# A change to a kernel

A Trainium2 kernel in raw Bass. Each change is traced through the code before it is run; then its result is given, and at the end why.

## The inputs

From the reference program:

~~~python
kernel_name = 'mk_prb_d1_jaxref_r4_01e920'
_drawn_inputs = setup_inputs
def setup_inputs(seed: int=0):
    np.random.seed(seed)
    _w = jnp.asarray
    def _L0_attn_setup():
        import jax, jax.numpy as jnp
        import numpy as np
        B, N, C = (2, 512, 256)
        H = 16
        D = C // H
        key = jax.random.key(seed)
        ks = jax.random.split(key, 5)
        s = 0.02
        return {'x': jax.random.normal(ks[0], (B, N, C), dtype=jnp.float32), 'qkv_w': jax.random.normal(ks[1], (C, 3 * C), dtype=jnp.float32) * s, 'qkv_b': jax.random.normal(ks[2], (3 * C,), dtype=jnp.float32) * s, 'proj_w': jax.random.normal(ks[3], (C, C), dtype=jnp.float32) * s, 'proj_b': jax.random.normal(ks[4], (C,), dtype=jnp.float32) * s}
    _L0_attn_in = _L0_attn_setup()
    def _L0_ffn_setup():
        import jax, jax.numpy as jnp
        import numpy as np
        DIM = 256
        HIDDEN = 768
        SCALE = 1.0 / 127.0
        def _dequant(w_int, dtype):
            return w_int.astype(dtype) * jnp.asarray(SCALE, dtype)
        key = jax.random.key(seed)
        k_x, k_g, k_u, k_d = jax.random.split(key, 4)
        x = jax.random.normal(k_x, (4, 512, DIM), dtype=jnp.float32)
        w_gate = jax.random.randint(k_g, (HIDDEN, DIM), -127, 128, dtype=jnp.int32)
        w_up = jax.random.randint(k_u, (HIDDEN, DIM), -127, 128, dtype=jnp.int32)
        w_down = jax.random.randint(k_d, (DIM, HIDDEN), -127, 128, dtype=jnp.int32)
        return {'x': x, 'w_gate': w_gate, 'w_up': w_up, 'w_down': w_down}
    _L0_ffn_in = _L0_ffn_setup()
    _d = {'L0_attn_x': _L0_attn_in['x'], 'L0_attn_qkv_w': _L0_attn_in['qkv_w'], 'L0_attn_qkv_b': _L0_attn_in['qkv_b'], 'L0_attn_proj_w': _L0_attn_in['proj_w'], 'L0_attn_proj_b': _L0_attn_in['proj_b'], 'L0_ffn_w_gate': _L0_ffn_in['w_gate'], 'L0_ffn_w_up': _L0_ffn_in['w_up'], 'L0_ffn_w_down': _L0_ffn_in['w_down']}
    _x0 = _d['L0_attn_x']
    _d['L0_attn_x'] = jax.random.normal(jax.random.fold_in(jax.random.key(seed), 1), (8, 512, 256), dtype=_x0.dtype)
    del _x0
    return _d
def setup_inputs(seed=0):
    import zlib
    import numpy as np
    out = dict(_drawn_inputs(seed))
    spreads = {}
    factors = {'L0_attn_qkv_w': 64.0,
     'L0_attn_qkv_b': 64.0,
     'L0_attn_proj_w': 64.0,
     'L0_attn_proj_b': 64.0}
    for name, (base, spread) in spreads.items():
        noise = np.random.default_rng([zlib.crc32(name.encode()), seed]).standard_normal(out[name].shape)
        drawn = base * np.exp(spread * noise) if base else spread * noise
        out[name] = jnp.asarray(drawn.astype(out[name].dtype))
    for name, factor in factors.items():
        out[name] = (out[name] * factor).astype(out[name].dtype)
    return out
~~~

## The kernel

This version passes the check below. Parts that the changes do not touch are left out, as marked.

~~~python
from contextlib import ExitStack
import concourse.bass as bass
from concourse import mybir
F32 = mybir.dt.float32
F32R = mybir.dt.float32r
I32 = mybir.dt.int32
ALU = mybir.AluOpType
ACT = mybir.ActivationFunctionType
AX_X = mybir.AxisListType.X
P = 128
ROWS = 8
TOK = 512
NT = TOK // P
C = 256
KC = C // P
HEADS = 16
HD = C // HEADS
HG = 4
NG = HEADS // HG
PAIRS = HEADS // 2
HID = 768
KH = HID // P
STEPS = NG * NT
LEAD = 6
SCALE = float(HD) ** -0.5
QUANT = 1.0 / 127.0
EPS = 1e-5
HALF = 64
STACK = 3 * HD
WITH_MAX = STACK + 2
CHUNK_BANKS = 3
WARM_UP = 8
SPREADS = 4
STACK_LOADS = 4
HIGH_AT = (0, 1)
HIGHS_IN_DRAM = (slice(0, 3, 2), slice(1, 3))
LOW_IN_DRAM = (1, 0)
BUSY_AFTER_LAST = 6
STEADY = [
    (0, 0, "up", 4, 0, (2,)), (0, 0, "gate", 4, 0, (0,)),
    (1, 0, "v", 1, 0, (1, 2)),
    (2, 0, "up", 5, 0, (1,)), (2, 0, "gate", 5, 0, (0,)), (2, 0, "max", 1, 0, (2,)),
    (3, 0, "proj", 0, -1, (2, 1)),
    (4, 0, "q", 0, 1, (0, 2)),
    (5, 0, "k", 0, 1, (1, 0)),
    (6, 0, "proj", 1, -1, (2, 1)), (6, 0, "max", 2, 0, (0,)),
    (7, 0, "q", 1, 1, (2, 0)),
    (8, 0, "k", 1, 1, (1, 2)),
    (9, 0, "down", 0, 0, (0, 1)),
    (10, 0, "down", 1, 0, (1, 2)), (10, 0, "max", 3, 0, (0,)),
    (11, 0, "up", 0, 1, (1,)), (11, 0, "gate", 0, 1, (0,)),
    (12, 0, "up", 1, 1, (2,)), (12, 0, "gate", 1, 1, (1,)),
    (13, 0, "up", 2, 1, (0,)), (13, 0, "gate", 2, 1, (2,)),
    (14, 0, "up", 3, 1, (1,)), (14, 0, "gate", 3, 1, (0,)), (14, 0, "max", 0, 1, (2,)),
    (15, 0, "v", 0, 1, (2, 1)),
]
ENDS = {"up": (0, 1)}
TWELFTHS = 12
TOGETHER = {("up", i): ("gate", i) for i in range(KH)}
IN_PARTS = tuple((kind, i) for kind in ("v", "q", "k", "proj") for i in range(2))
WPREP = ("wgate", "wup", "wdown")
FIRST_IN_ORDER = [
    (0, 0, "xn", 0, 1), (0, 0, "xn", 1, 1), (1, 0, "q", 0, 1), (1, 2, "k", 0, 1),
# ... lines 64 to 72 stand in the diff
    (15, 1, "v", 0, 1), (15, 2, "up", 3, 1),
]
FIRST = [c + ((n % CHUNK_BANKS,),) for n, c in enumerate(FIRST_IN_ORDER)]
def any_chunk(like, kind, i):
    return True
def is_max(like, kind, i):
    return kind == "max"
def in_parts(like, kind, i):
    return like >= 0 and (kind, i) in IN_PARTS
def freed_by_act(like, kind, i):
    return kind in ("v", "up") or like >= 0 and kind in ("q", "k", "proj")
def freed_by_dve(like, kind, i):
    return in_parts(like, kind, i) or kind != "max" and not freed_by_act(like, kind, i)
def first_on_act(like, kind, i):
    return kind == "gate" or like == -1 and kind in ("xn", "q", "k") + WPREP
SPLITS = (("xn", 0), ("xn", 1), ("q", 0), ("k", 0), ("q", 1), ("k", 1))
WHOLE_AT = {item: n % 2 for n, item in enumerate(SPLITS)}
SQUARES_AFTER = (("k", 1), ("up", 0), ("wdown", 2))
DECISION_AFTER = ("v", 0)
STATS_AT = ((8, 1), (9, 1), (9, 2), (10, 1))
AVERAGE_AT = (10, 2)
RESID_AT = ((8, 0), (9, 0))
ROW1_STATS_AT = ((4, 2), (5, 1), (5, 2), (6, 1))
ROW1_AVERAGE_AT = (13, 2)
PROJ_LOW_AT = (12, 0)
TURN_AT = ((13, 1), (14, 1))
ROW1_TURN_AT = ((0, 1), (0, 2))
TOKENS_SPLIT_AT = ((2, 1), (3, 1))
HIGH_DELAY = 5
FIRST_HIGH_DELAY = 2
SLOTS = 3
LEAVE, INVERT, DIVIDE, RETURN, HIGH, LOW = 1, 2, 2, 4, 5, 5
class Row:
    def __init__(self, at, like):
        self.at, self.like = at, like
    def has(self, offset):
        return 0 <= self.like + offset < ROWS
def chunks_of(like):
    if like < 0:
        return FIRST
    return [c for c in STEADY if 0 <= like + c[4] < ROWS and not (like == ROWS and c[2] == "proj")]
def rows_of(engine, step):
    step(Row(-1, -1))
    step(Row(0, 0))
    with engine.Fori(1, ROWS - 2) as b:
        step(Row(b, 1))
    step(Row(ROWS - 2, ROWS - 2))
    step(Row(ROWS - 1, ROWS - 1))
    step(Row(ROWS, ROWS))
def count(row, which, chunk=None, kind=None, index=None):
    like = row.like
    mine = chunks_of(like)
    if chunk is None:
        (chunk,) = [c for c in mine if c[2:4] == (kind, index)]
    total = sum(which(r, *c[2:4]) for r in range(-1, like) for c in chunks_of(r))
    total += sum(which(like, *c[2:4]) for c in mine[:mine.index(chunk) + 1])
    return total + sum(which(0, *c[2:4]) for c in STEADY) * (row.at - like)
def chunk_named(like, kind, index):
    (chunk,) = [c for c in chunks_of(like) if c[2:4] == (kind, index)]
# ... lines 132 to 138 left out
def halved_up_to(row, chunk):
    before = sum(len(halved_of(r)) for r in range(row.like)) + halved_of(row.like).index(chunk) + 1
    return before + len(halved_of(1)) * (row.at - row.like)
def users_before(row, chunk):
    users = []
    for bank in chunk[5]:
        mine = chunks_of(row.like)
        for back in range(row.like + 2):
            r = Row(row.at - back, row.like - back)
            found = [c for c in (chunks_of(r.like) if back else mine[:mine.index(chunk)]) if bank in c[5]]
# ... lines 149 to 152 left out
def build(nc, x, qkv_w, qkv_b, proj_w, proj_b, w_gate, w_up, w_down, out):
# ... lines 154 to 156 left out
    q_spread = nc.dram_tensor("q_spread", [C, 3, TOK], F32, kind="Internal").ap()
    x_turned = nc.dram_tensor("x_turned", [C, TOK], F32, kind="Internal").ap()
    k_spread = nc.dram_tensor("k_spread", [C, 3, TOK], F32, kind="Internal").ap()
    with ExitStack() as ctx:
# ... lines 161 to 164 left out
        def sem(name):
            return ctx.enter_context(nc.semaphore(name))
# ... lines 167 to 176 left out
        xn = sb("xn", [P, NT, C])
# ... lines 178 to 180 left out
        moments = sb("moments", [P, NT, 2])
        rstd = sb("rstd", [P, NT])
        minus_half = sb("minus_half", [P, NT])
        eps = sb("eps", [P, NT])
        xn_t = [sb(f"xn_t{i}", [P, KC, TOK], F32R) for i in "hl"]
        qk_parts = [sb(f"qk_parts{i}", [P, 2, 2, TOK], F32R) for i in range(KC)]
        ot_parts = sb("ot_parts", [P, KC, 2, TOK], F32R)
        q_stack = sb("q_stack", [P, PAIRS, TOK], F32R)
        k_stack = sb("k_stack", [P, PAIRS, TOK], F32R)
        v_ones = sb("v_ones", [P, NT, HEADS, 2 * HD])
        probs = sb("probs", [P, 2, HG, TOK])
        neg_max = sb("neg_max", [P, 2, 2, 2 * NT])
        max_t = [sb(f"max_t{i}", [HG * NT, P], F32R) for i in "hl"]
        low_squares = sb("low_squares", [P, 3])
        all_exact = sb("all_exact", [1, 1], I32)
        o_blocks = sb("o_blocks", [P, TOK // 32, 2 * HD])
        inv_sum = sb("inv_sum", [P, TOK // 32])
        o_norm = sb("o_norm", [P, TOK // 32, 2, HD])
        ot = sb("ot", [P, TOK])
        v_part = sb("v_part", [P, TOK])
        p_part = sb("p_part", [P, KC, TOK])
        gated = sb("gated", [P, 2, TOK])
        hid = sb("hid", [P, 2, TOK])
        hid_t = [sb(f"hid_t{i}", [P, KH, TOK], F32R) for i in "hl"]
        resid = sb("resid", [P, NT, C])
        raw = probs[:, :, :, :].rearrange("p a h n -> p (a h n)")
        raw_qkv = raw[:, 0:KC * 3 * C].rearrange("p (k n) -> p k n", k=KC)
        raw_p = raw[:, KC * 3 * C:KC * 4 * C].rearrange("p (k n) -> p k n", k=KC)
        raw_g = raw[:, KC * 4 * C:KC * 4 * C + KH * C]
        raw_u = v_ones[:, :, :, :].rearrange("p a h n -> p (a h n)")[:, 0:KH * C]
        raw_d = sb("raw_d", [P, KH * C])[:, :]
        whole = raw_d[:, 0:2 * TOK].rearrange("p (a n) -> p a n", a=2)
        w_last = raw_d[:, 2 * TOK:2 * TOK + C]
        st_bank = ps("st_bank", [P, 2, TOK])
        s_bank = ps("s_bank", [P, 2, TOK])
        o_bank = ps("o_bank", [P, TOK])
        dense = ps("dense", [P, CHUNK_BANKS, TOK])
        w_in = [sem(f"w_in_{n}") for n in ("qkv", "p", "g", "u", "d")]
        qk_bias_in = sem("qk_bias_in")
        v_bias_in = sem("v_bias_in")
        v_bias_wide = sem("v_bias_wide")
        v_bias_projected = sem("v_bias_projected")
        p_bias_ready = sem("p_bias_ready")
        bias_in = sem("bias_in")
        x0_in = [sem(f"x0_in{i}") for i in range(2)]
        x_in = sem("x_in")
# ... lines 227 to 232 stand in the diff
        ident_ready = sem("ident_ready")
        const_pool = sem("const_pool")
        ones_ready = sem("ones_ready")
        v_ones_ready = sem("v_ones_ready")
        w_high = sem("w_high")
        w_low = sem("w_low")
        w_float = sem("w_float")
        w_down_float = sem("w_down_float")
        w_p_low = sem("w_p_low")
        squares_done = sem("squares_done")
        squares_sum = sem("squares_sum")
        exact_known = sem("exact_known")
        st_done = sem("st_done")
        exp_done = sem("exp_done")
        s_done = sem("s_done")
        max_done = sem("max_done")
        pv_done = sem("pv_done")
        o_left = sem("o_left")
        inv_done = sem("inv_done")
        even_divided = sem("even_divided")
        odd_divided = sem("odd_divided")
        ot_done = sem("ot_done")
        ot_high = sem("ot_high")
        ot_low0 = sem("ot_low0")
        ot_low1 = sem("ot_low1")
        last_left = sem("last_left")
        last_inv = sem("last_inv")
        last_divided = sem("last_divided")
        last_ot = sem("last_ot")
        w_last_in = sem("w_last_in")
        last_projected = sem("last_projected")
        last_added = sem("last_added")
        dense_done = sem("dense_done")
        act_done = sem("act_done")
        act_free = sem("act_free")
        dve_free = sem("dve_free")
        split_high = sem("split_high")
        split_low = sem("split_low")
        max_high = sem("max_high")
        max_low = sem("max_low")
        hid_product = sem("hid_product")
        hid_high = sem("hid_high")
        hid_low = sem("hid_low")
        half_made = sem("half_made")
        stats_done = sem("stats_done")
        moments_done = sem("moments_done")
# ... lines 279 to 287 left out
        def left_at(row, step, slot, delay, groups=range(NG)):
# ... lines 289 to 291 left out
            for g in groups:
                for back in (0, 1):
                    r = Row(row.at - back, row.like - back)
                    if r.has(0) and SLOTS * (NT * (g + 1) - STEPS * back) == at:
# ... lines 296 to 304 left out
        def wait_freed(engine, row, chunk, bank=None):
            if chunk[2] == "max":
                engine.wait_ge(max_low, count(row, is_max, chunk))
            elif freed_by_act(row.like, *chunk[2:4]) and (not in_parts(row.like, *chunk[2:4]) or bank == chunk[5][0]):
                engine.wait_ge(act_free, count(row, freed_by_act, chunk))
            else:
                engine.wait_ge(dve_free, count(row, freed_by_dve, chunk))
# ... lines 312 to 315 left out
        def splits_at(row, step, slot):
            if row.like == -1:
                return []
            items = [("xn", n) for n in range(KC) if (step, slot) == TOKENS_SPLIT_AT[n] and row.has(0) and row.has(1)]
            if slot == 1:
                items += [c[2:4] for c in chunks_at(row, step - 1, 0) if c[2:4] in SPLITS]
            return [(item, len(SPLITS) * row.at + SPLITS.index(item)) for item in items]
        def gates_at(row, step, slot):
            if row.like == -1:
                return [c for c in chunks_at(row, step, slot) if c[2] == "gate"]
            return [c for c in chunks_at(row, step, 0) if c[2] == "gate" and slot == 2]
        def ups_first(row, step, slot):
            ups = [c[3] for c in chunks_at(row, step, slot) if c[2] == "up"]
            return [c for c in chunks_of(row.like) if c[2] == "gate" and c[3] in ups]
        def hidden_at(row, step, slot):
            found = []
            for back in (1, 0):
                r = Row(row.at - back, row.like - back)
                if -1 <= r.like <= ROWS:
                    before = SLOTS * (STEPS * back + step) + slot - (FIRST_HIGH_DELAY if r.like < 0 else HIGH_DELAY)
                    found += [(r, c) for c in chunks_of(r.like) if c[2] == "up" and SLOTS * c[0] + c[1] == before]
            return found
        def number(row, kind, index):
            return count(row, lambda like, k, i: k == kind, kind=kind, index=index)
# ... lines 340 to 353 left out
        def measured_at(row, step, slot):
            if row.like == -1 and (step, slot) in ROW1_STATS_AT:
                return ROW1_STATS_AT.index((step, slot)), 1
            if row.has(0) and row.has(2) and (step, slot) in STATS_AT:
                return STATS_AT.index((step, slot)), row.at + 2
            return None
        def turned_at(row, step, slot):
            if row.like == 0 and (step, slot) in ROW1_TURN_AT:
                return ROW1_TURN_AT.index((step, slot)), 1
            if row.has(0) and row.has(2) and (step, slot) in TURN_AT:
                return TURN_AT.index((step, slot)), row.at + 2
            return None
        def averaged_at(row, step, slot):
            if row.like == -1 and (step, slot) == ROW1_AVERAGE_AT:
                return 1
            if row.has(0) and row.has(2) and (step, slot) == AVERAGE_AT:
                return row.at + 2
            return None
        def weight_place(kind, i):
            w = {"wgate": w_g, "wup": w_u, "wdown": w_d}[kind]
            if kind == "wdown":
                return w, (slice(None), slice(2 * i, 2 * i + 2), slice(None))
            return w, (slice(None), slice(None), slice(C * i, C * (i + 1)))
        @block.sync
        def _(sp):
            def load_x(at):
                for q in range(NT):
                    sp.dma_start(xn[32 * q:32 * (q + 1), :, :], x_blocks[at, q]).then_inc(x_in, 16)
            def turn(at):
                sp.wait_ge(turn_done, KC * at)
                places = x_turned.rearrange("(b r) (q n) -> q r b n", r=32, q=NT)
                for q in range(NT):
                    sp.dma_start(places[q], xn[32 * q:32 * (q + 1), :, :].rearrange("p t c -> p (t c)").rearrange(
                        "p (b n) -> p b n", n=P)).then_inc(turned_out, 16)
                sp.wait_ge(turned_out, 16 * NT * at)
                sp.dma_start(xn_wide, x_turned.rearrange("(k p) n -> p k n", p=P)).then_inc(turned_in, 16)
            def raw_weight(n, dst, src):
                sp.dma_start(dst, src).then_inc(w_in[n], 16)
            def spread_heads(row, kind, i):
                to, which = (q_spread, 0) if kind == "q" else (k_spread, 1)
                mine = to[P * i:P * (i + 1)]
                if row.like == -1:
                    sp.wait_ge(act_done, count(row, first_on_act, kind=kind, index=i))
                else:
                    sp.wait_ge(split_high, len(SPLITS) * row.at + SPLITS.index((kind, i)) + 1)
                high = qk_parts[i][:, which, HIGH_AT[which], :].bitcast(F32)
                sp.dma_start(mine[:, HIGHS_IN_DRAM[which]],
                             high.unsqueeze(1).broadcast_to([P, 2, TOK])).then_inc(spread[i], 16)
                if row.like == -1:
                    sp.wait_ge(dve_free, count(row, freed_by_dve, kind=kind, index=i))
                else:
                    sp.wait_ge(split_low, len(SPLITS) * row.at + SPLITS.index((kind, i)) + 1)
                sp.dma_start(mine[:, LOW_IN_DRAM[which]],
                             qk_parts[i][:, which, 1 - HIGH_AT[which], :].bitcast(F32)).then_inc(spread[i], 16)
            def load_later_weights():
                raw_weight(4, raw_d.bitcast(I32).rearrange("p (k n) -> p k n", n=HID),
                           w_down.rearrange("(k p) n -> p k n", p=P))
                raw_weight(1, raw_p, proj_w.rearrange("(k p) n -> p k n", p=P))
                sp.dma_start(v_bias[:, :], qkv_b[2 * C:3 * C].rearrange("(k p) -> p k", p=P),
                             allow_slow_non_contiguous=True).then_inc(v_bias_in, 16)
                sp.dma_start(p_bias[:, :], proj_b.partition_broadcast(P)).then_inc(bias_in, 16)
            def heads_spread(row, i):
                if row.like >= 0:
# ... lines 417 to 425 stand in the diff
                        both = parts[P * (g // 2):P * (g // 2 + 1)].rearrange("(p r e d) a n -> r e (d a) p n", p=2, r=2,
                                                                             e=2)[:, g % 2]
# ... lines 428 to 433 stand in the diff
                for part in range(2):
                    at = STACK + part
                    sp.dma_start(q_stack[at:at + HALF + 1:HALF, 2 * g:2 * g + 2].bitcast(F32),
                                 max_t[part][:, :].bitcast(F32)).then_inc(max_in[g], 16)
            def store(row, half):
                tiles = slice(half * NT // 2, (half + 1) * NT // 2)
                sp.wait_ge(bias_in, 16)
                sp.wait_ge(projected, KC * (row.at - 1) + half + 1)
                sp.dma_start(out_rows[row.at - 1, :, tiles], resid[:, tiles, :]).then_inc(out_done[half], 16)
            def load_resid(row, half):
                tiles = slice(half * NT // 2, (half + 1) * NT // 2)
                if row.has(-1):
                    sp.wait_ge(bias_in, 16)
                    sp.wait_ge(out_done[half], 16 * row.at)
                sp.dma_start(resid[:, tiles, :], x_rows[row.at, :, tiles]).then_inc(resid_in[half], 16)
            def step(row):
                if row.like == -1:
                    for half in range(2):
                        tiles = slice(half * NT // 2, (half + 1) * NT // 2)
                        sp.dma_start(xn[:, tiles, :], x_rows[0, :, tiles]).then_inc(x0_in[half], 16)
                    sp.dma_start(qk_bias[:, :], qkv_b[0:2 * C].rearrange("(k p) -> p k", p=P),
                                 allow_slow_non_contiguous=True).then_inc(qk_bias_in, 16)
                    raw_weight(0, raw_qkv, qkv_w.rearrange("(k p) n -> p k n", p=P))
                    raw_weight(2, raw_g.bitcast(I32).rearrange("p (k n) -> p k n", n=C),
                               w_gate.rearrange("(k p) n -> p k n", p=P))
                    raw_weight(3, raw_u.bitcast(I32).rearrange("p (k n) -> p k n", n=C),
                               w_up.rearrange("(k p) n -> p k n", p=P))
# ... lines 461 to 470 stand in the diff
                if row.has(0):
                    load_max(row, 1)
                if row.has(0) and row.has(-1):
                    store(row, 0)
                if row.has(1):
                    spread_heads(row, "q", 0)
                if row.has(0):
# ... lines 478 to 489 stand in the diff
                if row.has(0):
                    load_resid(row, 1)
                if row.has(1):
                    spread_heads(row, "q", 1)
                if row.has(1):
                    spread_heads(row, "k", 1)
                    load_stack(row, 1)
                if row.has(1):
                    heads_spread(row, 1)
                if row.has(0):
                    load_max(row, 3)
                if row.like == -1:
                    load_stack(row, 2)
                    load_stack(row, 3)
                    load_max(row, 0)
                elif row.has(1):
                    load_stack(row, 2)
                    load_max(row, 0)
                    if row.has(2):
                        turn(row.at + 2)
                    load_stack(row, 3)
                if row.like == ROWS:
                    for tiles in (slice(0, 2), slice(2, 3), slice(3, 4)):
                        sp.wait_ge(last_added, tiles.stop)
                        sp.dma_start(out_rows[row.at - 1, :, tiles],
                                     resid[:, tiles, :]).then_inc(out_done[tiles.start // 2], 16)
                    sp.wait_ge(out_done[0], 16 * ROWS)
                    sp.wait_ge(out_done[1], 16 * (ROWS + 1))
            rows_of(sp, step)
        @block.gpsimd
        def _(pool):
            nc.gpsimd.memset(ident[:, :], 0.0).then_inc(ident_zero, 1)
            pool.wait_ge(ident_zero, 1)
            nc.gpsimd.affine_select(out=ident[:, :], in_=ident[:, :], compare_op=ALU.not_equal, fill=1.0, base=0,
                                    pattern=[[-1, P]], channel_multiplier=1).then_inc(ident_ready, 1)
            nc.gpsimd.memset(minus_half[:, :], -0.5)
            nc.gpsimd.memset(eps[:, :], EPS).then_inc(const_pool, 1)
            nc.gpsimd.memset(k_stack[:, :, :].bitcast(F32), 1.0).then_inc(ones_ready, 1)
            pool.wait_ge(const_pool, 1)
            def deviation(number):
                pool.wait_ge(moments_done, NT * (number + 1))
                nc.gpsimd.tensor_tensor(rstd[:, :], moments[:, :, 1], eps[:, :], ALU.add).then_inc(var_done, 1)
                pool.wait_ge(var_done, number + 1)
                nc.gpsimd.tensor_tensor(rstd[:, :], rstd[:, :], minus_half[:, :], ALU.pow).then_inc(rstd_done, 1)
            def normalise(row, number):
                pool.wait_ge(const_pool, 1)
                pool.wait_ge(rstd_done, number + 1)
                if row.like >= 0:
                    pool.wait_ge(split_low, len(SPLITS) * row.at + SPLITS.index(("xn", 1)) + 1)
                for t in range(NT):
                    nc.gpsimd.tensor_scalar(xn_blocks[:, :, t, :], xn[:, t, :].rearrange("p (b r) -> p b r", r=32), moments[:, t, 0:1], rstd[:, t:t + 1],
                                            ALU.subtract, ALU.mult).then_inc(xn_done, 1)
            def hidden_product(row, chunk):
                m = chunk[3]
                (up,) = [c for c in chunks_of(row.like) if c[2:4] == ("up", m)]
                wait_freed(pool, row, up)
# ... lines 546 to 548 left out
            def hidden_low(row, chunk):
                m = chunk[3]
                pool.wait_ge(hid_high, number(row, "up", m))
                nc.gpsimd.tensor_tensor(hid_t[1][:, m, :], gated[:, m % 2, :], hid_t[0][:, m, :].bitcast(F32),
                                        ALU.subtract).then_inc(hid_low, 1)
            def split_into_low(item, n):
                kind, i = item
                pool.wait_ge(split_high, n + 1)
                if kind == "xn":
                    both, high, low = xn_wide[:, i, :], xn_t[0][:, i, :], xn_t[1][:, i, :]
                else:
                    both = whole[:, WHOLE_AT[kind, i], :]
                    which = 0 if kind == "q" else 1
                    high, low = (qk_parts[i][:, which, at, :] for at in (HIGH_AT[which], 1 - HIGH_AT[which]))
                nc.gpsimd.tensor_tensor(low, both, high.bitcast(F32), ALU.subtract).then_inc(split_low, 1)
# ... lines 564 to 570 left out
            def add_projection(row, chunk):
                i = chunk[3]
                pool.wait_ge(act_free, count(row, freed_by_act, chunk))
                pool.wait_ge(dve_free, count(row, freed_by_dve, chunk))
                both = resid[:, 2 * i:2 * i + 2, :]
                nc.gpsimd.tensor_tensor(both, p_part[:, i, :].rearrange("p (t c) -> p t c", t=2), both, ALU.add
# ... lines 577 to 582 left out
            def step(row):
                if row.like == -1:
                    deviation(0)
                    pool.wait_ge(dense_done, count(row, any_chunk, kind="wup", index=2))
                    nc.gpsimd.memset(v_ones[:, :, :, :], 1.0).then_inc(v_ones_ready, 1)
                for s in range(STEPS):
                    for slot in range(SLOTS):
# ... lines 590 to 596 left out
                        if row.has(0) and (s, slot) in RESID_AT:
                            half = RESID_AT.index((s, slot))
# ... lines 599 to 614 left out
                        for chunk in gates_at(row, s, slot) if row.has(0) else ups_first(row, s, slot):
# ... lines 616 to 622 left out
        def _(act):
# ... lines 624 to 635 left out
            def take(row, chunk):
                _, _, kind, i, offset, _ = chunk
                bank = halves(dense[:, chunk[5][0], :]) if in_parts(row.like, kind, i) else bank_of(chunk)
                act.wait_ge(dense_done, count(row, any_chunk, chunk))
                if kind in ("q", "k") and row.has(0):
                    n = len(SPLITS) * row.at + SPLITS.index((kind, i))
# ... lines 642 to 645 left out
                elif kind == "xn":
                    nc.scalar.activation(halves(xn_t[0][:, i, :]), bank, ACT.Copy).then_inc(act_done, 1)
                elif kind in ("q", "k"):
# ... lines 649 to 652 left out
                elif kind == "v":
                    if row.has(0):
                        if row.like > 0 or i == 0:
                            act.wait_ge(dve_free, count(Row(row.at - 1 + (i == 0), row.like - 1 + (i == 0)), freed_by_dve,
                                                        kind="v", index=1 - i))
# ... lines 658 to 663 left out
                elif kind == "proj":
# ... lines 665 to 667 left out
                elif kind == "max":
                    places = dense[0:HG * NT, chunk[5][0], 0:P]
                    if count(Row(row.like, row.like), is_max, chunk) > 1:
                        act.wait_ge(max_in[(i - 1) % NG], 32 * (row.at + (1 if i else 0) + offset))
                    nc.scalar.activation(max_t[0][:, :], places, ACT.Copy).then_inc(max_high, 1)
                elif kind == "gate":
# ... lines 674 to 677 left out
                elif kind == "up":
# ... lines 679 to 685 left out
            def split_into_high(row, item, n):
                kind, i = item
                if kind == "xn":
                    act.wait_ge(turned_in, 16 * (row.at + 1))
                    act.wait_ge(dense_done, count(row, any_chunk, kind="gate", index=KH - 1))
                    both, high = xn_wide[:, i, :], xn_t[0][:, i, :]
                else:
                    wait_freed(act, row, chunk_named(row.like, kind, i))
                    both = whole[:, WHOLE_AT[kind, i], :]
# ... lines 695 to 697 left out
                nc.scalar.activation(high, both, ACT.Copy).then_inc(split_high, 1)
            def square_lows(n):
                kind, w = (("wgate", w_g), ("wup", w_u), ("wdown", w_d))[n]
                act.wait_ge(dve_free, count(Row(-1, -1), freed_by_dve, kind=kind, index=2))
# ... lines 702 to 708 left out
            def attention_high(row, g):
                i = g // 2
                act.wait_ge(ot_done, 2 * row.at + i + 1)
                if row.has(-1):
                    act.wait_ge(dense_done, count(row, any_chunk, kind="proj", index=1))
                nc.scalar.activation(ot_parts[:, i, 0, :], ot[:, :], ACT.Copy).then_inc(ot_high, 1)
            def hidden_high(row, chunk):
                m = chunk[3]
                act.wait_ge(hid_product, number(row, "up", m))
                nc.scalar.activation(hid_t[0][:, m, :], gated[:, m % 2, :], ACT.Copy).then_inc(hid_high, 1)
            def step(row):
                if row.like == -1:
                    split_high_of_weights(0, w_qkv[0][:, :, 0:C], raw_qkv[:, :, 0:C])
                for s in range(STEPS):
                    for slot in range(SLOTS):
                        if row.has(0) and slot in (0, 2):
# ... lines 725 to 729 left out
                        for chunk in sorted(chunks_at(row, s, slot), key=lambda c: row.has(0) and c[2] != "max"):
                            if chunk[2] not in ("gate", "down"):
                                take(row, chunk)
                            if row.like == -1 and chunk[2] == "gate":
                                take(row, chunk)
                            if row.like == -1 and chunk[2:4] == ("xn", 1):
                                split_high_of_weights(0, w_qkv[0][:, :, C:3 * C], raw_qkv[:, :, C:3 * C])
                            if row.like == -1 and chunk[2:4] == ("gate", 1):
# ... lines 738 to 740 left out
                            if row.like == -1 and chunk[2:4] in SQUARES_AFTER:
                                square_lows(SQUARES_AFTER.index(chunk[2:4]))
                        if row.has(0):
# ... lines 744 to 749 left out
        def _(dve):
            def statistics(t):
                nc.vector.bn_stats(stats[:, t, :], xn[:, t, :]).then_inc(stats_done, 1)
            def statistics_done(number):
                dve.wait_ge(stats_done, NT * (number + 1))
            def turn_blocks(half, number):
                dve.wait_ge(xn_done, NT * (number + 1))
                n = C // 64
                nc.vector.transpose(xn[:, 2 * half:2 * half + 2, :].rearrange("p t c -> p (t c)"),
                                    xn_blocks[:, n * half:n * (half + 1), :, :].rearrange("p b t r -> p (b t r)")
                                    ).then_inc(turn_done, 1)
            def normalise_first():
                dve.wait_ge(rstd_done, 1)
                for t in range(NT):
                    nc.vector.tensor_scalar(xn[:, t, :], xn[:, t, :], moments[:, t, 0:1], rstd[:, t:t + 1],
# ... lines 765 to 768 left out
            def maxima(row, s, half):
                g, pair, qt, n, ahead = pair_ahead(row, s, half)
                dve.wait_ge(s_done, n + 1)
                nc.vector.tensor_reduce(neg_max[:, g % 2, :, NT * pair + qt], score_bank(row, half)[:, :, :], AX_X,
                                        ALU.max, negate=True).then_inc(max_done, 1)
            def take(row, chunk):
                _, _, kind, i, offset, _ = chunk
                bank = bank_of(chunk)
                if first_on_act(row.like, kind, i):
                    dve.wait_ge(act_done, count(row, first_on_act, chunk))
                else:
                    dve.wait_ge(dense_done, count(row, any_chunk, chunk))
                if kind == "xn":
                    nc.vector.tensor_tensor(halves(xn_t[1][:, i, :]), bank, halves(xn_t[0][:, i, :].bitcast(F32)),
                                            ALU.subtract).then_inc(dve_free, 1)
                elif kind in ("q", "k"):
# ... lines 785 to 790 left out
                elif kind == "gate":
                    part = halves(gated[:, i % 2, :])
                    nc.vector.scalar_tensor_tensor(part, part, 1.0, bank, ALU.add, ALU.mult).then_inc(dve_free, 1)
                elif kind == "down":
                    dve.wait_ge(resid_ready, NT * row.at + 2 * i + 2)
                    both = resid[:, 2 * i:2 * i + 2, :]
                    nc.vector.tensor_tensor(both, bank, both, ALU.add).then_inc(dve_free, 1)
# ... lines 798 to 801 left out
            def split_maxima(row, chunk):
                dve.wait_ge(max_high, count(row, is_max, chunk))
                nc.vector.tensor_tensor(max_t[1][:, :], dense[0:HG * NT, chunk[5][0], 0:P], max_t[0][:, :].bitcast(F32),
                                        ALU.subtract).then_inc(max_low, 1)
            def add_part(row, chunk):
                _, _, kind, i, _, _ = chunk
                part = dense[:, chunk[5][1], :]
                if kind == "proj":
                    dve.wait_ge(dense_done, count(row, any_chunk, chunk))
                    dve.wait_ge(dve_free, count(of_row(row, -1), freed_by_dve, kind="down", index=i))
                    both = resid[:, 2 * i:2 * i + 2, :]
                    nc.vector.tensor_tensor(both, part.rearrange("p (t c) -> p t c", t=2), both, ALU.add
                                            ).then_inc(dve_free, 1)
                    return
                dve.wait_ge(act_free, count(row, freed_by_act, chunk))
# ... lines 817 to 832 left out
            def both_return(row, g):
# ... lines 834 to 838 left out
                elif row.like > 0:
                    dve.wait_ge(ot_low1, row.at)
                nc.vector.transpose(ot[:, :], o_norm[:, :, :, :].rearrange("p b a d -> p (b a d)")).then_inc(ot_done, 1)
            def last_group():
# ... lines 843 to 860 left out
                dve.wait_ge(dve_free, count(Row(ROWS - 1, ROWS - 1), freed_by_dve, kind="down", index=1))
# ... lines 862 to 880 left out
            def prepare(after):
                if after == ("xn", 1):
# ... lines 883 to 885 left out
                elif after == ("k", 0):
                    to_float(3, raw_u)
                elif after == ("wdown", 2):
# ... lines 889 to 891 left out
                elif after == DECISION_AFTER:
# ... lines 893 to 919 left out
                                split_maxima(row, chunk)
                        for chunk in chunks_at(row, s, 0) if slot == 2 else ():
                            if in_parts(row.like, *chunk[2:4]):
                                add_part(row, chunk)
                        if measured and measured[0] == 0:
                            dve.wait_ge(x_in, 16 * NT * measured[1])
                        if measured:
                            statistics(measured[0])
                        if averaged is not None:
                            average()
                        if turned_at(row, s, slot):
                            turn_blocks(*turned_at(row, s, slot))
                        attention_out(row, s, slot)
                        if row.like == -1:
                            for chunk in chunks_at(row, s, slot):
                                if freed_by_dve(-1, *chunk[2:4]):
                                    take(row, chunk)
                                prepare(chunk[2:4])
                        else:
                            for chunk in gates_at(row, s, slot):
                                take(row, chunk)
            rows_of(dve, step)
        @block.tensor
        def _(pe):
            SPLIT = ((0, 0), (1, 0), (0, 1))
            STATIONARY_EXACT = ((0, 0), (0, 1))
            MOVING_EXACT = ((0, 0), (1, 0))
            def scores_t(row, s, half):
                g, kt = s // NT, s % NT
                n = 2 * (STEPS * row.at + s) + half
                pair = 2 * g + half
                if kt == 0 and half == 0:
                    pe.wait_ge(max_in[g], 32 * (row.at + 1))
                if after_scores(row, s - 1):
                    pe.wait_ge(exp_done, n - 1)
                elif after_scores(row, s) and half == 1:
                    pe.wait_ge(max_done, 2 * STEPS * ROWS)
                elif STEPS * row.like + s > 0 or half > 0:
                    pe.wait_ge(exp_done, n)
                else:
                    pe.wait_ge(max_done, 2 * LEAD)
                for r in range(2):
                    rows = slice(HALF * r, HALF * r + WITH_MAX)
                    done = nc.tensor.matmul(transposed_bank(row, s, half)[:, r, :],
                                            k_stack[rows, pair, P * kt:P * (kt + 1)], q_stack[rows, pair, :],
                                            start=True, stop=True, tile_position=(HALF * r, 0))
                done.then_inc(st_done, 1)
# ... lines 967 to 974 stand in the diff
                    pe.wait_ge(max_done, n - 1)
                for r in range(2):
                    rows = slice(HALF * r, HALF * r + STACK)
                    done = nc.tensor.matmul(score_bank(row, half)[:, r, :], q_stack[rows, pair, P * qt:P * (qt + 1)],
                                            k_stack[rows, pair, :], start=True, stop=True, tile_position=(HALF * r, 0))
                done.then_inc(s_done, 1)
            def probs_v(row, s):
                g, kt = (s - 1) % STEPS // NT, (s - 1) % NT
                n = STEPS * row.at + s
                pe.wait_ge(exp_done, 2 * n)
                if s == 1:
                    wait_freed(pe, of_row(row, -1), chunk_named(row.like - 1, "v", 0))
                if s == 1 + NT // 2:
                    wait_freed(pe, row, chunk_named(row.like, "v", 1))
                if kt == 0 and STEPS * row.like + s > 1:
                    pe.wait_ge(o_left, NG * row.at + s // NT)
                for j in range(HG):
                    done = nc.tensor.matmul(o_bank[32 * j:32 * (j + 1), :], v_ones[:, kt, 8 * (g // 2) + 2 * j + g % 2, :],
                                            probs[:, (s - 1) % 2, j, :], start=kt == 0, stop=kt == NT - 1,
                                            tile_position=(0, 32 * j))
                done.then_inc(pv_done, 1)
            def product(bank, stationary, moving, tiles, parts=SPLIT, moving_low=None):
                for n, (a, b) in enumerate(parts):
                    if b == 1 and moving_low is not None:
                        pe.wait_ge(dve_free, moving_low)
                    for k in range(tiles):
                        done = nc.tensor.matmul(bank, stationary(a, k), moving(b, k), start=n == 0 and k == 0,
                                                stop=n == len(parts) - 1 and k == tiles - 1)
                return done
            def terms_in(spec):
                return len(spec[3])
            def half_product(spec, swap, some=slice(None)):
                banks, stationary, moving, terms = spec
                for n, (a, b, k) in list(enumerate(terms))[some]:
                    for r in range(2):
                        h = (r + swap) % 2
                        rows = slice(HALF * r, HALF * (r + 1))
                        done = nc.tensor.matmul(banks[h], stationary(h, a, k)[rows], moving(h, b, k)[rows],
                                                start=swap == 0 and n == 0, stop=swap == 1 and n == len(terms) - 1,
                                                tile_position=(HALF * r, 0))
                return done
            def product_in_parts(row, chunk, part):
                _, _, kind, i, _, _ = chunk
                if kind == "v":
                    terms = [(h, a, b, k) for h in range(2) for a, b in SPLIT for k in range(KC)]
                elif kind == "proj":
                    terms = [(h, a, b, k) for h in range(2) for k in range(KC) for a, b in ((0, 0), (0, 1), (1, 0))]
# ... lines 1022 to 1027 left out
                for at in range(cut) if part == 0 else [cut + part - 1 if kind in ("v", "proj") else cut]:
# ... lines 1029 to 1039 left out
                    for r in range(2):
                        rows = slice(HALF * r, HALF * (r + 1))
# ... lines 1042 to 1050 left out
                        done = nc.tensor.matmul(bank, stationary, moving, start=terms[at] == of_each[h][0],
                                                stop=terms[at] == of_each[h][-1] and (kind in ("v", "proj") or part == 2),
                                                tile_position=(HALF * r, 0))
# ... lines 1054 to 1056 left out
            def terms_of(parts, tiles):
                return [(a, b, k) for a, b in parts for k in range(tiles)]
# ... lines 1059 to 1063 left out
            def chunk_before(row, chunk, exact):
                _, _, kind, i, offset, _ = chunk
                bank = dense[:, chunk[5][0], :]
                if kind == "xn":
# ... lines 1068 to 1070 left out
                if kind in ("q", "k"):
                    if kind == "q" and i == 0:
                        pe.wait_ge(act_done, count(row, first_on_act, kind="xn", index=1))
# ... lines 1074 to 1076 left out
                    low = count(row, freed_by_dve, kind="xn", index=1) if kind == "q" and i == 0 else None
# ... lines 1078 to 1084 left out
                if kind in ("gate", "up"):
                    w = w_g if kind == "gate" else w_u
                    if kind == "gate" and i == 0:
                        pe.wait_ge(dve_free, count(row, freed_by_dve, kind="wup", index=2))
# ... lines 1089 to 1103 left out
            def transposed_rows(bank, i):
                for t in range(NT):
                    done = nc.tensor.transpose(bank[:, tile(t)], xn[:, t, tile(i)], ident[:, :])
                return done
            def chunk_products(row, chunk, exact):
# ... lines 1109 to 1116 left out
                done.then_inc(dense_done, 1)
            def made_together(row, chunk):
                return [chunk] + [c for c in chunks_of(row.like) if c[2:4] == TOGETHER.get(chunk[2:4])]
            def spec_of(row, chunk, exact):
# ... lines 1121 to 1126 left out
                if kind == "up":
# ... lines 1128 to 1141 left out
            def end_product(row, chunk, exact, part):
                if in_parts(row.like, *chunk[2:4]):
                    if part > 0:
                        done = product_in_parts(row, chunk, part)
                    if part == 2:
                        done.then_inc(dense_done, 1)
# ... lines 1148 to 1150 left out
                ahead, behind = (0, of_all) if long_product(chunk) else ENDS[chunk[2]]
                some = (slice(0, ahead), slice(ahead, of_all - behind), slice(of_all - behind, of_all))[part]
# ... lines 1153 to 1157 left out
                if some.stop == of_all:
                    done.then_inc(dense_done, len(made_together(row, chunk)))
# ... lines 1160 to 1192 left out
            def chunks(row, s, slot, exact):
                for chunk in chunks_at(row, s, slot):
                    if row.like == -1 or chunk[2] == "max":
                        chunk_products(row, chunk, exact)
                    if row.like == -1 and chunk[2:4] == ("xn", 1):
# ... lines 1198 to 1207 left out
            def step(row, exact):
                for s in range(STEPS):
# ... lines 1210 to 1216 left out
                    if row.has(0):
# ... lines 1218 to 1224 left out
                    if row.has(0):
# ... lines 1226 to 1236 left out
                    if row.has(0) and not after_scores(row, s):
                        scores_t(row, s, 1)
                    ahead = product_at(row, s + 1)
                    if pair_ahead(row, s, 1):
                        scores(row, s, 1)
                    if ahead:
                        begin_product(row, ahead, exact)
# ... lines 1244 to 1279 left out
~~~

## The check

Each version is built for the chip and then run in the instruction-level simulator with its race detector on. The run must end, and the outputs must be finite and agree with the reference within bounds. A version can fail by a data race, a semaphore race, a deadlock, NaN or inf, wrong values, a read of memory that it has not written, or a refusal by the build. The simulator fills memory that was never written with NaN and refuses most reads of bytes that still belong to an earlier tile.

## Change 1, to the kernel above

~~~diff
--- before.py
+++ after.py
@@ -64,9 +64,8 @@
     (2, 0, "wgate", 0, 1), (2, 0, "wgate", 1, 1), (2, 0, "wgate", 2, 1),
     (3, 0, "wup", 0, 1), (3, 0, "wup", 1, 1), (3, 0, "wup", 2, 1),
     (4, 0, "q", 1, 1), (5, 0, "k", 1, 1),
-    (7, 0, "gate", 0, 1), (8, 0, "up", 0, 1),
-    (10, 2, "gate", 1, 1),
-    (11, 2, "up", 1, 1),
+    (10, 1, "gate", 0, 1), (10, 2, "up", 0, 1),
+    (11, 1, "gate", 1, 1), (11, 2, "up", 1, 1),
     (12, 1, "wdown", 0, 1), (12, 1, "wdown", 1, 1), (12, 2, "gate", 2, 1),
     (13, 1, "wdown", 2, 1), (13, 2, "up", 2, 1),
     (14, 1, "max", 0, 1), (14, 2, "gate", 3, 1),
@@ -227,6 +226,7 @@
         resid_in = [sem(f"resid_in{i}") for i in range(2)]
         spread = [sem(f"spread{i}") for i in range(KC)]
         stack_in = [sem(f"stack_in{g}") for g in range(NG)]
+        first_stack_in = [sem(f"first_stack_in{pair}") for pair in range(2)]
         max_in = [sem(f"max_in{g}") for g in range(NG)]
         out_done = [sem(f"out_done{i}") for i in range(2)]
         ident_zero = sem("ident_zero")
@@ -417,9 +417,7 @@
                     sp.wait_ge(bias_in, 16)
                 sp.wait_ge(spread[i], 16 * SPREADS * (row.at + 2))
             def load_stack(row, g):
-                if row.like == -1:
-                    sp.wait_ge(ones_ready, 1)
-                else:
+                if row.like >= 0:
                     sp.wait_ge(st_done, 2 * STEPS * row.at + 2 * NT * (g + 1))
                 for half in range(2):
                     for stack, parts in ((q_stack, q_spread), (k_stack, k_spread)):
@@ -428,6 +426,15 @@
                         first = HALF * half
                         sp.dma_start(stack[first:first + STACK, 2 * g:2 * g + 2].bitcast(F32),
                                      both[half]).then_inc(stack_in[g], 16)
+            def load_first_stack():
+                sp.wait_ge(ones_ready, 1)
+                for pair in range(2):
+                    for stack, parts in ((q_stack, q_spread), (k_stack, k_spread)):
+                        both = parts[0:P].rearrange("(p r e d) a n -> r e (d a) p n", p=2, r=2, e=2)[:, 0]
+                        for half in range(2):
+                            first = HALF * half
+                            sp.dma_start(stack[first:first + STACK, pair].bitcast(F32),
+                                         both[half][:, pair]).then_inc(first_stack_in[pair], 16)
             def load_max(row, g):
                 sp.wait_ge(bias_in, 16)
                 sp.wait_ge(max_low, count(row, is_max, kind="max", index=g))
@@ -461,10 +468,7 @@
                 if row.like == 0:
                     sp.wait_ge(dense_done, count(Row(-1, -1), any_chunk, kind="wdown", index=2))
                     sp.dma_start(w_last, proj_w[P:2 * P]).then_inc(w_last_in, 16)
-                if row.like == -1:
-                    sp.wait_ge(dense_done, count(row, any_chunk, kind="xn", index=1))
-                    load_x(1)
-                elif row.has(2):
+                if row.has(0) and row.has(2):
                     if row.like == 0:
                         turn(1)
                     load_x(row.at + 2)
@@ -478,12 +482,18 @@
                     load_resid(row, 0)
                 if row.has(1):
                     spread_heads(row, "k", 0)
+                if row.like == -1:
+                    sp.wait_ge(dense_done, count(row, any_chunk, kind="xn", index=1))
+                    load_x(1)
                 if row.has(0):
                     load_max(row, 2)
                 if row.has(0) and row.has(-1):
                     store(row, 1)
                 if row.has(1):
                     heads_spread(row, 0)
+                if row.like == -1:
+                    load_first_stack()
+                elif row.has(1):
                     load_stack(row, 0)
                 if row.like == -1:
                     load_later_weights()
@@ -967,8 +977,11 @@
             def scores(row, s, half):
                 g, p, qt, n, ahead = pair_ahead(row, s, half)
                 pair = 2 * g + p
-                if p == 0 and qt == 0:
-                    pe.wait_ge(stack_in[g], 16 * STACK_LOADS * (row.at + ahead + 1))
+                if g == 0 and row.like == -1:
+                    if qt == 0:
+                        pe.wait_ge(first_stack_in[p], 16 * STACK_LOADS)
+                elif p == 0 and qt == 0:
+                    pe.wait_ge(stack_in[g], 16 * STACK_LOADS * (row.at + ahead + (g > 0)))
                 if row.like >= 0:
                     pe.wait_ge(max_done, n)
                 elif STEPS * row.like + s + LEAD > 0:
~~~

### Trace

1. Hunks, in order.
 - `FIRST_IN_ORDER`: gate 0 and up 0 go from (7,0), (8,0) to (10,1), (10,2). Gate 1 goes from (10,2) to (11,1), and up 1 stays at (11,2). Touches `dense`, `gated`, `hid`, `hid_t`, `dense_done`, `act_done`, `act_free`, `dve_free`.
 - New semaphores `first_stack_in[0..1]`.
 - `load_stack` loses `ones_ready` for row -1.
 - New `load_first_stack`: 8 DMAs into pairs 0 and 1 of `q_stack`, `k_stack`.
 - `load_x(1)` leaves the early place, and the condition becomes `row.has(0) and row.has(2)`.
 - `load_x(1)` is put after `spread_heads(row, "k", 0)`, and `load_first_stack()` replaces `load_stack(row, 0)` in row -1.
 - `scores`: new wait in row -1 for g = 0, and the `stack_in` target becomes `row.at + ahead + (g > 0)`.

2. Do bank numbers or counts shift? `FIRST` gives bank `n % CHUNK_BANKS` by list position. The four entries keep their sequence gate 0, up 0, gate 1, up 1, and no entry is added. Every `count(...)` sums over list positions, so all thresholds stay the same. The times still rise through the list: (5,0), (10,1), (10,2), (11,1), (11,2), (12,1).

3. Can the bunched chunks deadlock? Gate 0 at (10,1) waits `dve_free` for wup 2, a chunk of step 3. Up 1 reuses the bank of gate 0 (positions three apart). Gate 0 is freed by DVE's `take` at (10,1), before PE gets to (11,2). DVE's gate take waits for `act_done`, which ACT raises at the same slot. PE, ACT, DVE and Pool walk the same (s, slot) grid, and no printed wait in these chunks points to a later slot. The maxima of step 10 need scores of step 10, which PE issues in that step. `wdown` at (12,1) already mixes a slot-1 chunk freed by DVE with scores. The exact place of scores among slots on DVE is left out. On the printed lines no cycle appears.

4. Is `gated` overwritten too early? It has two slots by `m % 2`. For row -1 the high of up 0 falls 2 slots after (10,2), at (11,1). Gate 1, in the same slot, writes `gated[:, 1]`, while `hidden_high` reads `gated[:, 0]`. Gate 2 rewrites slot 0 at (12,2), three slots after the high on ACT's own queue. The Pool reader `hidden_low` also sits at (11,1), and the DVE writer comes after ACT. Lines 674 to 677, which would hold ACT's wait for that Pool read, are left out. In steady rows an up at (11,0) has its high at +5 slots, and ACT takes the gate two later at +8, a closer spacing than the 4 slots now given from (11,1) to (12,2). The wait is not printed, so this stays a small residue. Up 1, high at (12,1), is unchanged.

5. What else hangs on gate 0, up 0, gate 1 by name? `SQUARES_AFTER` contains ("up", 0), so `square_lows(1)` now runs at (10,2). It waits `dve_free` for wup 2, long met. It still precedes `wdown` 2 at (13,1) and v 0 at (15,1), where the decision is taken. Its scratch operand is in lines 702 to 708, left out. ACT's work after gate 1 shifts one or two slots, and it still follows `load_later_weights`, which has no printed wait.

6. `load_first_stack` shapes. `parts[0:P]` as "(p r e d) a n -> r e (d a) p n" gives [2, 2, 48, 2, 512]. `[:, 0]` gives [2, 48, 2, 512], `both[half]` gives [48, 2, 512], and `[:, pair]` gives [48, 512]. The destination `stack[first:first + STACK, pair]` is [48, 512]. This is the same mapping as the old `2 * g:2 * g + 2` with g = 0, where index p meets pair p. Partitions come from dim 0, at 0 or 64. Every byte the old load wrote is written.

7. Semaphore amounts. Per pair: two stacks times two halves is 4 DMAs of 16, thus 64. PE waits `16 * STACK_LOADS` = 64, the full count. A full total is what the Trainium skill's DMA page calls landed. The only wait target is the total of all increments, so no partial fill can meet it. There are two semaphores for two pairs, so the DMAs of pair 1 cannot fill the count of pair 0.

8. Does PE wait before each pair's first read? In row -1 scores begin at step 10 (LEAD = 6). For g = 0 each p has a qt = 0, and the wait is placed there, per p. Whichever way `pair_ahead` orders p and qt, a pair's first tile is qt = 0 if qt ascends. Its lines are left out, but the old guard on p = 0, qt = 0 relied on the same start.

9. `stack_in` targets. For g = 0 outside row -1, the score position s + 6 lies in group 0 only if s ≥ 10, so ahead = 1. Row 0: the target is 64·(0+1+0) = 64, and row 0's `load_stack(row, 0)` makes 64, since row -1 adds none now. Middle row b: the target is 64(b+1) after b+1 loads. Row 6: the target is 64·7, loads in rows 0 to 6 make 7. Row 7 has no next row. For g = 1 in row -1: 64·(-1+1+1) = 64, and `load_stack(row, 1)` in row -1 gives 64. For g = 3 in row 0 with ahead = 0: 64·1, loaded in row -1. All agree. A bool added to `row.at` in the loop also occurs in `Row(row.at - 1 + (i == 0), ...)`.

10. Removed `ones_ready` wait. `load_stack` for g = 1, 2, 3 in row -1 comes after `load_first_stack()` on the same SP sequencer, which waited `ones_ready`, so the memset is ordered before all of them. PE reads of the ones rows in `scores_t` come after PE's waits on `first_stack_in`, hence after the memset.

11. Overwrites in row 0. `load_stack(row, 0)` waits `st_done` ≥ 8. PE raised these after waiting both `first_stack_in` values, so the first load has landed and its readers have finished. `q_spread` is rewritten in row 0 by `spread_heads(row, "q", 0)`, which waits `split_high`, which follows a PE chunk of row 0, which follows PE's waits on both first loads and on `stack_in[1]`. The DRAM reads are therefore complete. The source is ready in row -1 because `heads_spread(row, 0)` waits `spread[0]` ≥ 64.

12. Moved `load_x(1)`. SP now first passes `spread_heads` of q 0 and k 0, which wait on ACT and DVE takes at steps 1 to 2. The first consumer is DVE at (4,2), `dve.wait_ge(x_in, 64)`. DVE has issued its k 0 take well before, so no cycle forms. The overwrite of `xn` still waits for `dense_done` of xn 1. In rows 0 to 5 `row.has(0) and row.has(2)` equals the old test. At row -1 the branch is skipped, so there is no second load or stray `turn`.

13. Does SP reach `load_first_stack` without needing step 10 of PE? Its waits are q 0, k 0, xn 1, spread 0 and `ones_ready`. All are early. The row -1 loads of q 1 and k 1 need steps 4 and 5. The g = 1 scores come at step 14, behind them.

14. Weighing. Every count, shape and order on the printed lines closes. The riskiest new access is PE's read of pair 1 in row -1, closed by `pe.wait_ge(first_stack_in[p], 16 * STACK_LOADS)`. The residue is the tighter gap around `gated[:, 0]` and the unseen scratch of `square_lows`. The forecast is that the version passes.

Verdict before the run: it passes the check (chance of passing: 87 in 100).

### Result

The version passed the check. It also gave the right result on a Trainium2 chip.

## Why change 1 passed

A near version failed with a semaphore race:

~~~text
SemaphoreRace: PE (I-2853) waits for semaphore $118 stack_in0 >= 64, which can be met by SP (I-73) (incremented it to 16), SP (I-74) (incremented it to 32), SP (I-75) (incremented it to 48), SP (I-76) (incremented it to 64) and also by SP (I-77) (incremented it to 80), SP (I-78) (incremented it to 96), SP (I-79) (incremented it to 112), SP (I-80) (incremented it to 128): on hardware the wait may pass after either.
~~~

From that version to this one:

~~~diff
--- before.py
+++ after.py
@@ -227,4 +227,5 @@
         spread = [sem(f"spread{i}") for i in range(KC)]
         stack_in = [sem(f"stack_in{g}") for g in range(NG)]
+        first_stack_in = [sem(f"first_stack_in{pair}") for pair in range(2)]
         max_in = [sem(f"max_in{g}") for g in range(NG)]
         out_done = [sem(f"out_done{i}") for i in range(2)]
@@ -434,5 +435,5 @@
                             first = HALF * half
                             sp.dma_start(stack[first:first + STACK, pair].bitcast(F32),
-                                         both[half][:, pair]).then_inc(stack_in[0], 16)
+                                         both[half][:, pair]).then_inc(first_stack_in[pair], 16)
             def load_max(row, g):
                 sp.wait_ge(bias_in, 16)
@@ -979,7 +980,7 @@
                 if g == 0 and row.like == -1:
                     if qt == 0:
-                        pe.wait_ge(stack_in[0], 16 * STACK_LOADS * (p + 1))
+                        pe.wait_ge(first_stack_in[p], 16 * STACK_LOADS)
                 elif p == 0 and qt == 0:
-                    pe.wait_ge(stack_in[g], 16 * STACK_LOADS * (row.at + ahead + 1 + (g == 0)))
+                    pe.wait_ge(stack_in[g], 16 * STACK_LOADS * (row.at + ahead + (g > 0)))
                 if row.like >= 0:
                     pe.wait_ge(max_done, n)
~~~

The easiest place to break is the split of the first load. `load_first_stack` issues 8 DMAs on SP in a row: 4 for pair 0, then 4 for pair 1. PE wants to start on pair 0 before pair 1 has landed.

The near version put all 8 on `stack_in[0]` and waited for `16 * STACK_LOADS * (p + 1)`, which is 64 for pair 0 out of a final 128. Its message says `stack_in0 >= 64` can be met by SP I-73 to I-76 and also by I-77 to I-80, the second four.

The rule is in the message and on the Trainium skill's DMA page: DMAs in flight finish independently, so early increments of later ones can fill the count.

In this version `.then_inc(first_stack_in[pair], 16)` gives each pair its own semaphore. Each ends at 4 × 16 = 64, and `pe.wait_ge(first_stack_in[p], 16 * STACK_LOADS)` asks for exactly that total.

`stack_in[0]` then receives nothing in row -1, so its targets drop to `row.at + ahead + (g > 0)`. For group 0, row 0 waits for 64, met by row 0's own `load_stack(row, 0)`. That load first waits for `st_done` ≥ 8, by which point PE has passed both first waits.

The trace in hindsight. The forecast was right. Step 7 decided it: 64 per pair, a wait on the full total, and separate semaphores.

Step 4 is false at "three slots after the high": (11,1) is slot 34 and (12,2) is slot 38, so the gap is 4. Step 12 is false at "takes at steps 1 to 2": q 0 and k 0 stand at (1,0) and (1,2), both in step 1.

Steps 3, 4, 5 and 8 leaned on left-out lines: the slot of the scores, ACT's wait in the gate take, the scratch of `square_lows`, and the order in `pair_ahead`. The pass settles, in the checker and in one correct chip result, that none of these doubts became a fault there.

To carry over. When one batch of DMAs is split so that a consumer can start on its first part, check that each partial wait has its own semaphore, unless the later part's increments are ordered after that wait or after the increments it counts, and that it asks for that semaphore's whole total so far, and recount every later target of the semaphore that lost increments.
